# A change to a kernel

A Trainium2 kernel in Tile. Each change is traced through the code before it is run; then its result is given, and at the end why.

## The inputs

From the reference program:

~~~python
kernel_name = 'mk_adj_resnorm_d4_adj_128_351ec7'
~~~

The reference program's inputs, by name, type and shape:

~~~text
x: float32 [4096, 128]
adj: float32 [4096, 4096]
L0_gnn_W: float32 [128, 128]
L0_gnn_a: float32 [256, 1]
L1_gnn_W0: float32 [3, 128, 256]
L1_gnn_b0: float32 [256]
L1_gnn_W1: float32 [3, 256, 128]
L1_gnn_b1: float32 [128]
L2_gnn_weight: float32 [128, 128]
L2_gnn_att_src: float32 [1, 4, 32]
L2_gnn_att_dst: float32 [1, 4, 32]
L2_gnn_bias: float32 [128]
L3_gnn_W_self: float32 [128, 128]
L3_gnn_W_neigh: float32 [128, 128]
~~~

## The kernel

This version passes the check below. Parts that the changes do not touch are left out, as marked.

~~~python
from collections import deque
from contextlib import ExitStack
import numpy as np
import concourse.bass as bass
import concourse.tile as tile
from concourse import mybir
from concourse.masks import make_identity
from concourse._compat import with_exitstack
F32 = mybir.dt.float32
BF16 = mybir.dt.bfloat16
I32 = mybir.dt.int32
AF = mybir.ActivationFunctionType
ALU = mybir.AluOpType
AX = mybir.AxisListType
PSUM = bass.MemoryType.PSUM
P = 128
IB = 512
TB = IB // P
WB = 2 * IB
OWN = 704
LN_EPS = 1e-5
# ... lines 22 to 25 left out
def adj_resnorm_d4(ctx: ExitStack, tc: tile.TileContext, x_in, xT_in, adj, adjT, w0g, w0gT, a0, w1a, b1a,
                   w1b, b1b, w2, w2T, att_src, att_dst, b2, w3s, w3n, out):
    nc = tc.nc
    N, F = x_in.shape
    NT = N // P
    NB = N // IB
    NW = N // WB
    HID = w1a.shape[2]
    HH = HID // P
    H = att_src.shape[1]
    FO = F // H
    const = ctx.enter_context(tc.tile_pool(name="const", bufs=1))
    state = ctx.enter_context(tc.tile_pool(name="state", bufs=1))
    small = ctx.enter_context(tc.tile_pool(name="small", bufs=3))
    def load_const(src, shape, name):
        t = const.tile(shape, F32, name=name)
        nc.scalar.dma_start(t, src)
        return t
    x = state.tile([P, NT, F], F32, name="x")
    xT = state.tile([P, N], F32, name="xT")
    W0T = load_const(w0gT, [P, F], "W0T")
    A0 = load_const(a0, [P, 2], "A0")
    W0 = load_const(w0g, [P, F], "W0")
    for g in range(NB):
        nc.scalar.dma_start(xT[:, g * IB:(g + 1) * IB], xT_in[:, g * IB:(g + 1) * IB])
    B1A = load_const(b1a, [P, HH], "B1A")
    B1B = load_const(b1b, [P, 1], "B1B")
    W2 = load_const(w2, [P, F], "W2")
    ATS = load_const(att_src.rearrange("o h f -> (h f) o"), [P, 1], "ATS")
    ATD = load_const(att_dst.rearrange("o h f -> (h f) o"), [P, 1], "ATD")
    B2R = load_const(b2.to_broadcast([P, F]), [P, F], "B2R")
    W2S = const.tile([P, F + H], F32, name="W2S")
    nc.scalar.dma_start(W2S[:, 0:F], w2T)
    W3 = const.tile([P, 2, F], F32, name="W3")
    nc.scalar.dma_start(W3[:, 0, :], w3n)
# ... lines 61 to 67 stand in the diff
    mv = const.tile([P, NT, 2], F32, name="mv")
    es = const.tile([P, NT, H], F32, name="es")
# ... lines 70 to 75 stand in the diff
        return t
    def transpose4(pool, name, src):
        p = pool.tile([P, TB, P], F32, name=name)
        for k in range(TB):
            nc.tensor.transpose(p[:, k, :], src(k), ident)
        return p
    def stats(r, t):
        st = small.tile([P, 6], F32, name="st")
        nc.vector.bn_stats(st, r)
        nc.vector.bn_aggr(mv[:, t, :], st)
    def normalize(r, g):
        tb = slice(g * TB, (g + 1) * TB)
        s = small.tile([P, TB], F32, name="rstd")
        nc.vector.tensor_scalar_add(s, mv[:, tb, 1], LN_EPS)
        nc.scalar.activation(s, s, AF.Sqrt)
        nc.vector.reciprocal(s, s)
        for k in range(TB):
            nc.vector.tensor_scalar(r[:, k, :], r[:, k, :], mv[:, g * TB + k, 0:1], s[:, k:k + 1],
                                    op0=ALU.subtract, op1=ALU.mult)
    def normalize_x(g, pool, name):
        normalize(x[:, g * TB:(g + 1) * TB, :], g)
        p = transpose4(pool, name, lambda k: x[:, g * TB + k, :])
        nc.scalar.copy(xT[:, g * IB:(g + 1) * IB], p.rearrange("p k i -> p (k i)"))
    def layer0_general(ps_acc, ps_tr, ps_mm):
        nc.scalar.dma_start(xT, xT_in)
        nc.scalar.dma_start(x, x_in.rearrange("(t p) f -> p t f", p=P))
        with tc.tile_pool(name="g0", bufs=1) as l0:
            hw = state.tile([P, NT, F], F32, name="hw", tag="v")
            ep = l0.tile([P, N], F32, name="ep")
            em = l0.tile([P, N], F32, name="em")
            with tc.tile_pool(name="g0a", bufs=2) as l0a, tc.tile_pool(name="g0ld", bufs=4) as ld:
                u = l0a.tile([P, NT, 2], F32, name="u", bufs=1)
                for g in range(NB):
                    blk = slice(g * IB, (g + 1) * IB)
# ... lines 110 to 113 left out
                    pn = ps_mm.tile([P, TB, F], F32, name="pmm")
# ... lines 115 to 134 left out
                for ib in range(NB):
# ... lines 136 to 150 left out
                    for s, e in ((0, ep), (1, em)):
                        pb = ps_mm.tile([P, IB], F32, name="pmm")
                        nc.tensor.matmul(pb, sel[:, s, :], parts, start=True, stop=True)
                        blk = e[:, ib * IB:(ib + 1) * IB]
# ... lines 155 to 162 left out
            with tc.tile_pool(name="g0r", bufs=2) as l0r:
# ... lines 164 to 193 left out
    def layer0(ld, ps_acc, ps_tr, ps_mm):
        with tc.tile_pool(name="l0", bufs=1) as l0, tc.tile_pool(name="l0w", bufs=2) as l0w, \
                tc.tile_pool(name="l0k", bufs=3) as l0k, \
                tc.tile_pool(name="ps_den", bufs=2, space=PSUM) as ps_den:
# ... lines 198 to 203 left out
            e = l0.tile([P, NT], F32, name="e")
            xe = l0.tile([P, NT], F32, name="xe")
            den = l0.tile([P, NT], F32, name="den")
            bad = l0.tile([P, NB * NB + 2], F32, name="bad")
# ... lines 208 to 210 left out
            for col in range(2):
                nc.vector.tensor_reduce(sel[:, col:col + 1],
                                        ident.rearrange("p (q c) -> p q c", q=4)[:, :, 3 * col:3 * col + 3],
                                        AX.XY, ALU.add)
            def split3(dst, col, v):
                for part in range(3):
                    nc.vector.tensor_copy(dst[:, :, col + part], v)
                    if part < 2:
                        nc.vector.tensor_sub(v, v, dst[:, :, col + part])
            WA = l0.tile([P, F + 2], F32, name="WA")
            pw = ps_mm.tile([P, 2], F32, name="pmm")
            nc.tensor.matmul(pw, W0T, A0, start=True, stop=True)
            nc.vector.tensor_copy(WA[:, 0:F], W0)
            nc.vector.tensor_copy(WA[:, F:F + 2], pw)
            for g in range(NB):
                tb = slice(g * TB, (g + 1) * TB)
                for half in range(2):
                    two = slice(g * TB + 2 * half, g * TB + 2 * half + 2)
                    pn = ps_mm.tile([P, 2, F + 2], F32, name="pmm")
                    for k in range(2):
                        t = g * TB + 2 * half + k
                        nc.tensor.matmul(pn[:, k, :], xT[:, t * P:(t + 1) * P], WA, start=True, stop=True)
# ... lines 233 to 238 stand in the diff
                return pos
            def edge_sums(pe, pos, j, wgt, first, last):
                for k in range(TB):
                    nc.tensor.matmul(pe[32 * k:32 * k + 32, :], wgt[:, j * TB + k, :], pos[:, k, :],
                                     start=first, stop=last)
            def columns(parts):
                pc = ps_tr.tile([P, TB, 2], F32, name="ptr")
                for k in range(TB):
                    nc.tensor.matmul(pc[:, k, :], parts[:, k * P:(k + 1) * P], sel, start=True, stop=True)
                return pc
            def product(p, j, a, first, last):
                for k in range(TB):
                    nc.tensor.matmul(p, hw[:, j * TB + k, :], a[:, k, :], start=first and k == 0,
                                     stop=last and k == TB - 1)
            def diagonal(i, p, pe, a, pos):
                product(p, i, a, i == 0, True)
                edge_sums(pe, pos, i, xp, True, True)
                nc.scalar.copy(numT[:, i * IB:(i + 1) * IB], p)
                nc.scalar.copy(edges[:, i * IB:(i + 1) * IB], pe)
            def add(i, p, pe):
                for acc, part in ((numT, p), (edges, pe)):
                    blk = acc[:, i * IB:(i + 1) * IB]
                    nc.vector.tensor_add(blk, part, blk)
            def above(i, kept):
                p = ps_acc.tile([P, IB], F32, name="pacc")
                pe = ps_mm.tile([P, IB], F32, name="pmm")
                for n, (j, a) in enumerate(kept):
# ... lines 266 to 268 left out
            rest = None
            kept = {}
            for i in range(NB):
                tb = slice(i * TB, (i + 1) * TB)
# ... lines 273 to 312 left out
                rest = (i, p, pe, own, pos)
# ... lines 314 to 318 left out
            def finish(i):
                tb = slice(i * TB, (i + 1) * TB)
                nc.vector.tensor_add(den[:, tb], columns(edges[:, i * IB:(i + 1) * IB])[:, :, 1], den[:, tb])
                z = small.tile([P, TB], F32, name="z")
                nc.vector.tensor_scalar_max(z, den[:, tb], 1e-27)
                nc.vector.reciprocal(z, z)
                nc.vector.scalar_tensor_tensor(z, den[:, tb], 0.0, z, op0=ALU.is_gt, op1=ALU.mult)
                q = transpose4(ps_tr, "ptr", lambda k: numT[:, (i * TB + k) * P:(i * TB + k + 1) * P])
                for k in range(TB):
                    t = i * TB + k
                    nc.vector.scalar_tensor_tensor(x[:, t, :], q[:, k, :], z[:, k:k + 1], x[:, t, :],
                                                   op0=ALU.mult, op1=ALU.add)
                    stats(x[:, t, :], t)
                normalize_x(i, ps_tr, "ptr")
            finished = []
            todo = []
            late = [lambda: diagonal(*rest), lambda: above(NB - 3, kept[NB - 3]), lambda: above(NB - 2, kept[NB - 2])]
            late_done = [[NB - 1], [NB - 3], [NB - 2]]
            for i in range(NB - 3):
                p = None
                for j in range(i + 3, NB):
                    a = chunk(ld, adjT, i, j)
# ... lines 341 to 343 left out
                    edge_sums(pe, masks(a), j, xp, j == i + 3, j == NB - 1)
                    product(p, j, a, j == i + 3, j == NB - 1)
                    if i == 0 and j == i + 3:
                        late.pop(0)()
                        todo += late_done.pop(0)
                    elif todo:
                        finished.append(todo.pop(0))
                        finish(finished[-1])
                add(i, p, pe)
                todo.append(i)
                if late:
                    late.pop(0)()
                    todo += late_done.pop(0)
            for i in todo:
                finish(i)
                finished.append(i)
            total = small.tile([P, 2], F32, name="total")
            nc.vector.tensor_reduce(total[:, 0:1], bad, AX.X, ALU.add)
            nc.vector.tensor_scalar(total[:, 1:2], total[:, 0:1], 0.0, None, op0=ALU.not_equal)
            pb = ps_mm.tile([1, 2], F32, name="pmm")
            nc.tensor.matmul(pb, ones, total, start=True, stop=True)
            nc.vector.tensor_copy(flag, pb[:, 1:2])
        return finished
# ... lines 367 to 373 stand in the diff
                if not usual:
                    layer0_general(ps_acc, ps_tr, ps_mm)
                    finished = list(range(NB))
# ... lines 377 to 387 stand in the diff
                W1B = l1h.tile([P, 3 * HH, F], F32, name="W1B")
                nc.scalar.dma_start(W1B, w1b.rearrange("k (h p) f -> p (k h) f", p=P))
                def elu(dst, p, bias):
                    r = l1w.tile([P, IB], F32, name="elu_r")
                    n = l1w.tile([P, IB], F32, name="elu_n")
                    nc.scalar.activation(r, p, AF.Relu, bias=bias)
                    nc.vector.tensor_scalar(n, p, bias, 0.0, op0=ALU.add, op1=ALU.min)
                    nc.scalar.activation(n, n, AF.Exp)
                    nc.vector.scalar_tensor_tensor(dst, n, -1.0, r, op0=ALU.add, op1=ALU.add)
                def propagate(stationary, order=range(NB), beside=None):
                    for ib in range(NB):
                        p = ps_acc.tile([P, IB], F32, name="pacc")
                        for n, c in enumerate(order):
                            a = chunk(ld, adjT, ib, c)
                            for k in range(TB):
                                nc.tensor.matmul(p, stationary(c * TB + k), a[:, k, :], start=n == 0 and k == 0,
                                                 stop=n == NB - 1 and k == TB - 1)
                            if beside and n == 0:
# ... lines 406 to 412 stand in the diff
                w2x = l1h.tile([P, HH, F], F32, name="w2x")
                nc.vector.tensor_scalar_mul(w2x, W1B[:, 2 * HH:3 * HH, :], 2.0)
                for ib, blk, p in propagate(lambda jt: x[:, jt, :], finished):
                    nc.scalar.copy(t1T[:, blk], p)
                    q = transpose4(ps_tr, "ptr", lambda k: t1T[:, (ib * TB + k) * P:(ib * TB + k + 1) * P])
                    nc.vector.tensor_copy(t1[:, ib * TB:(ib + 1) * TB, :], q)
                v = state.tile([P, NT, F], F32, name="v")
                for ib, blk, p in propagate(lambda jt: t1[:, jt, :]):
                    t2T = l1w.tile([P, IB], F32, name="t2T")
                    nc.vector.scalar_tensor_tensor(t2T, p, 2.0, xT[:, blk], op0=ALU.mult, op1=ALU.subtract)
                    for hh in range(HH):
                        ph = ps_mm.tile([P, IB], F32, name="pmm")
                        for k, r in enumerate((xT[:, blk], t1T[:, blk], t2T)):
                            nc.tensor.matmul(ph, W1A[:, k, hh * P:(hh + 1) * P], r, start=k == 0, stop=k == 2)
                        elu(hT[:, hh, blk], ph, B1A[:, hh:hh + 1])
                    q = ps_tr.tile([P, TB, F], F32, name="ptr")
                    for k in range(TB):
                        for hh in range(HH):
                            nc.tensor.matmul(q[:, k, :], hT[:, hh, (ib * TB + k) * P:(ib * TB + k + 1) * P],
# ... lines 432 to 438 stand in the diff
                for ib, blk, p in propagate(lambda jt: v[:, jt, :], beside=times_w1):
                    lvT = l1w.tile([P, IB], F32, name="t2T")
                    nc.scalar.copy(lvT, p)
                    q = transpose4(ps_tr, "ptr", lambda k: lvT[:, k * P:(k + 1) * P])
                    nc.vector.tensor_copy(w[:, ib * TB:(ib + 1) * TB, :], q)
                    ph = ps_mm.tile([P, IB], F32, name="pmm")
                    for hh in range(HH):
                        nc.tensor.matmul(ph, wd[:, hh, :], hT[:, hh, blk], start=hh == 0, stop=hh == HH - 1)
                    nc.scalar.copy(h0T[:, blk], ph)
            ps_d = enter(name="ps_d", bufs=1, space=PSUM)
            ps_nd = enter(name="ps_nd", bufs=1, space=PSUM)
            ps_p = enter(name="ps_p", bufs=1, space=PSUM)
# ... lines 451 to 474 stand in the diff
                    for k in range(2):
                        t = ib * TB + 2 * half + k
                        nc.tensor.matmul(pn[:, k, :], xT[:, t * P:(t + 1) * P], W2S, start=True, stop=True)
                    nc.scalar.activation(cs[:, two, :], pn[:, :, F:F + H], AF.Exp, scale=0.2)
                    nc.scalar.activation(es[:, two, :], pn[:, :, F:F + H], AF.Exp, scale=0.8)
                    for k in range(2):
# ... lines 481 to 498 stand in the diff
                def __init__(self, mp, hp):
                    self.mp, self.hp = mp, hp
                    self.E = lambda nt, h: es[:, nt, 2 * hp + h:2 * hp + h + 1]
                def squares(self, nt, l2w, bufs):
                    if nt % 2 == 0:
                        self.a2 = ld.tile([P, 2, WB], F32, name="chunk")
                        nc.sync.dma_start(self.a2, adj[self.mp, nt // 2])
                    a = self.a2[:, nt % 2, :]
                    sq = l2w.tile([P, OWN], F32, name="sq", bufs=bufs)
                    nc.scalar.activation(sq, a[:, 0:OWN], AF.Square)
                    if self.hp == 1:
                        junk = l2w.tile([P, WB], BF16, name="junk")
                        nc.scalar.activation(junk, a, AF.Copy, accum_out=deg[:, nt, self.mp:self.mp + 1])
                    return a, sq
                def targets(self):
                    self.D = []
                    for h in range(2):
                        d = ps_d.tile([P, 2, IB], F32, name=f"d{h}")
                        for mb in range(2):
                            nc.tensor.matmul(d[:, mb, :], selD[:, 2 * self.hp + h, :],
                                             dv[:, self.mp * WB + mb * IB:self.mp * WB + (mb + 1) * IB],
                                             start=True, stop=True)
                        self.D.append(d.rearrange("p b i -> p (b i)"))
                def step(self, nt, l2w, bufs, a, sq):
                    E, D = self.E, self.D
                    tau = l2w.tile([P, 2, WB], F32, name="tau", bufs=bufs[0])
                    tau2 = l2w.tile([P, 2, WB], F32, name="tau2", bufs=bufs[1])
                    nc.vector.scalar_tensor_tensor(tau[:, 0, :], D[0], E(nt, 0), a, op0=ALU.max, op1=ALU.mult)
                    nc.gpsimd.tensor_tensor(tau2[:, 0, OWN:WB], tau[:, 0, OWN:WB], a[:, OWN:WB], ALU.mult)
                    nc.vector.scalar_tensor_tensor(tau2[:, 0, 0:OWN], D[0][:, 0:OWN], E(nt, 0), sq,
                                                   op0=ALU.max, op1=ALU.mult)
                    nc.vector.scalar_tensor_tensor(tau[:, 1, :], D[1], E(nt, 1), a, op0=ALU.max, op1=ALU.mult)
                    nc.gpsimd.tensor_tensor(tau2[:, 1, :], tau[:, 1, :], a, ALU.mult)
                    return tau, tau2
                def product(self, is_den, nt, r):
                    if nt == 0 and is_den:
                        self.den = ps_nd.tile([P, IB], F32, name="den")
                    elif nt == 0:
                        self.num = ps_nd.tile([P, IB], F32, name="num")
                    acc = self.den if is_den else self.num
                    for h in range(2):
                        for mb in range(2):
                            q = 32 * (2 * h + mb)
                            nc.tensor.matmul(acc[q:q + 32, :], weights(nt, 2 * self.hp + h, is_den),
# ... lines 543 to 549 stand in the diff
                    yield
                    rd = small.tile([P, TB, 4], F32, name="rd")
                    nc.vector.reciprocal(rd, q.rearrange("p k (g f) -> p k g f", f=FO)[:, :, :, 0])
                    yield
                    q = transpose4(ps_x, "px", lambda k: self.nd[:, 0, k * P:(k + 1) * P])
                    yield
                    z = l2w.tile([P, TB, 2, 2, FO], F32, name="z")
                    nc.vector.tensor_mul(z.rearrange("p k h b f -> p (k h b) f"),
                                         q.rearrange("p k (g f) -> p (k g) f", f=FO),
                                         rd.rearrange("p k g -> p (k g)")[:, :, None].to_broadcast([P, TB * 4, FO]))
                    for mb in range(2):
                        xb = x[:, (2 * self.mp + mb) * TB:(2 * self.mp + mb + 1) * TB,
                               2 * self.hp * FO:(2 * self.hp + 2) * FO].rearrange("p k (h f) -> p k h f", f=FO)
                        eng = nc.vector if (self.mp, self.hp) == (NW - 1, H // 2 - 1) else nc.gpsimd
                        eng.tensor_tensor(xb, z[:, :, :, mb, :], xb, ALU.add)
# ... lines 565 to 600 stand in the diff
                    blk = slice(ib * IB, (ib + 1) * IB)
                    last = mp == NW - 1
                    p = (ps_nd.tile([P, IB], F32, name="num") if last and ib % 2 else ps_p.tile([P, IB], F32, name="pp"))
                    for c in range(2):
                        a = chunk(ld, adjT, ib, 2 * mp + c)
                        for k in range(TB):
                            nc.tensor.matmul(p, y[:, (2 * mp + c) * TB + k, :], a[:, k, :],
                                             start=c == 0 and k == 0, stop=c == 1 and k == TB - 1)
                            yield c == 1 and k == TB - 1
                    if mp == 0:
                        nc.scalar.copy(acc3[:, blk], p)
                    else:
                        nc.vector.tensor_add(acc3[:, blk], p, acc3[:, blk])
                    if last:
                        layer3_out(ib)
# ... lines 616 to 622 stand in the diff
                                                   op0=ALU.mult, op1=ALU.add)
# ... lines 624 to 677 stand in the diff
                        if r is not None or queue[0].gi_frame is not None:
# ... lines 679 to 730 stand in the diff
                    one(pieces)
            for _ in layer3_product(NW - 1):
                pass
    network(True)
    with tc.If(nc.values_load(flag[0:1, 0:1], min_val=0, max_val=P) != 0):
        network(False)
def kernel(x, adj, L0_gnn_W, L0_gnn_a, L1_gnn_W0, L1_gnn_b0, L1_gnn_W1, L1_gnn_b1, L2_gnn_weight,
           L2_gnn_att_src, L2_gnn_att_dst, L2_gnn_bias, L3_gnn_W_self, L3_gnn_W_neigh):
    import concourse.bacc as bacc
    from concourse.bass_utils import run_bass_kernel_spmd
    x, adj = np.asarray(x), np.asarray(adj)
    def blocks(v, rows, cols):
        return v.reshape(v.shape[0] // rows, rows // P, P, v.shape[1] // cols, cols).transpose(3, 0, 2, 1, 4)
    column_blocks = lambda v: np.asarray(v).reshape(-1, P).T
    host = {
        "x": x, "xT": x.T, "adj": blocks(adj, 2 * P, 2 * IB), "adjT": blocks(adj.T, IB, IB),
# ... lines 747 to 753 left out
    for name, value in host.items():
        v = np.ascontiguousarray(value)
        arrays[f"in_{name}"] = v
        args.append(nc.dram_tensor(f"in_{name}", v.shape, mybir.dt.from_np(v.dtype), kind="ExternalInput").ap())
    args.append(nc.dram_tensor("out_0", x.shape, mybir.dt.from_np(x.dtype), kind="ExternalOutput").ap())
# ... lines 759 to 762 left out
~~~

## The check

Each version is built for the chip and then run in the instruction-level simulator with its race detector on. The run must end, and the outputs must be finite and agree with the reference within bounds. A version can fail by a data race, a semaphore race, a deadlock, NaN or inf, wrong values, a read of memory that it has not written, or a refusal by the build. The simulator fills memory that was never written with NaN and refuses most reads of bytes that still belong to an earlier tile. Tile gives a tile its slot at its first write; tiles of one tag take their slots in the order in which the code first writes them, while other ready work may be reordered; a deadlock over slots is found when the kernel is built.

## Change 1, to the kernel above

~~~diff
--- before.py
+++ after.py
@@ -61,7 +61,6 @@
     nc.scalar.dma_start(W3[:, 1, :], w3s)
     ident = const.tile([P, P], F32, name="ident")
     make_identity(nc, ident)
-    nc.gpsimd.tensor_tensor(W3[:, 1, :], W3[:, 1, :], ident, ALU.add)
     ones = const.tile([P, 1], F32, name="ones")
     nc.vector.memset(ones, 1.0)
     rdeg = const.tile([P, NT], F32, name="rdeg")
@@ -70,6 +69,31 @@
     cs = const.tile([P, NT, H], F32, name="cs")
     deg = const.tile([P, NT, NW], F32, name="deg")
     flag = const.tile([1, 1], I32, name="flag")
+    WD = const.tile([P, 96], F32, name="WD")
+    selD = const.tile([96, H, P], BF16, name="selD")
+    def later_constants(psum, name):
+        with tc.tile_pool(name="setup", bufs=1) as pool:
+            att = pool.tile([P, 2, H], F32, name="att")
+            nc.vector.memset(att, 0.0)
+            for h in range(H):
+                hp = slice(h * FO, (h + 1) * FO)
+                nc.vector.tensor_copy(att[hp, 0, h:h + 1], ATS[hp, :])
+                nc.vector.tensor_copy(att[hp, 1, h:h + 1], ATD[hp, :])
+            nc.vector.memset(WD, 0.0)
+            pw = psum.tile([P, 2, H], F32, name=name)
+            nc.tensor.matmul(pw, W2, att.rearrange("p s h -> p (s h)"), start=True, stop=True)
+            nc.vector.tensor_copy(W2S[:, F:F + H], pw[:, 0, :])
+            for part in range(3):
+                nc.vector.tensor_copy(WD[:, 32 * part:32 * part + H], pw[:, 1, :])
+            rows = pool.tile([96, H], F32, name="rows")
+            nc.vector.tensor_reduce(rows, ident[0:96, :].rearrange("p (q c) -> p c q", q=4)[:, 0:H, 0:3], AX.X, ALU.add)
+            nc.vector.tensor_copy(selD, rows[:, :, None].to_broadcast([96, H, P]))
+            nc.vector.tensor_tensor(W3[:, 1, :], W3[:, 1, :], ident, ALU.add)
+            mean = pool.tile([P, P], F32, name="mean")
+            nc.vector.memset(mean, 1.0 / F)
+            pw = psum.tile([P, 2 * F], F32, name=name)
+            nc.tensor.matmul(pw, mean, W3.rearrange("p s f -> p (s f)"), start=True, stop=True)
+            nc.vector.tensor_sub(W3.rearrange("p s f -> p (s f)"), W3.rearrange("p s f -> p (s f)"), pw)
     def chunk(pool, src, ib, c, name="chunk"):
         t = pool.tile([P, TB, IB], F32, name=name)
         nc.sync.dma_start(t, src[ib, c])
@@ -233,6 +257,7 @@
                     nc.vector.tensor_copy(u[:, two, :], pn[:, :, F:F + 2])
                     nc.scalar.copy(hw[:, two, :], pn[:, :, 0:F])
                 split3(both[:, tb, :], 0, u[:, tb, 0])
+            later_constants(ps_mm, "pmm")
             def masks(a):
                 pos = l0w.tile([P, TB, IB], BF16, name="pos", bufs=4)
                 nc.vector.tensor_scalar(pos, a, 0.0, None, op0=ALU.is_gt)
@@ -367,7 +392,6 @@
     def network(usual):
         with ExitStack() as whole:
             enter = lambda **kw: whole.enter_context(tc.tile_pool(reuse_waits="tile", **kw))
-            l1_pools = ExitStack()
             with ExitStack() as first, ExitStack() as l1h_pool:
                 ps_acc, ps_tr, ps_mm = [first.enter_context(tc.tile_pool(name=n, bufs=2, space=PSUM, reuse_waits="tile"))
                                         for n in ("ps_acc", "ps_tr", "ps_mm")]
@@ -377,11 +401,8 @@
                 ld = enter(name="ld", bufs=6)
                 if usual:
                     finished = layer0(ld, ps_acc, ps_tr, ps_mm)
-                l2f = enter(name="l2f", bufs=1)
                 dv = state.tile([96, N], BF16, name="dv")
-                selD = state.tile([96, H, P], BF16, name="selD")
-                l1 = l1_pools.enter_context(tc.tile_pool(name="l1", bufs=1, reuse_waits="tile"))
-                l1w = l1_pools.enter_context(tc.tile_pool(name="l1w", bufs=2, reuse_waits="tile"))
+                l1w = enter(name="l1w", bufs=2)
                 l1h = l1h_pool.enter_context(tc.tile_pool(name="l1h", bufs=1, reuse_waits="tile"))
                 W1A = l1h.tile([P, 3, HID], F32, name="W1A")
                 nc.scalar.dma_start(W1A, w1a.rearrange("k p f -> p k f"))
@@ -406,7 +427,7 @@
                                 beside(p, ib)
                         yield ib, slice(ib * IB, (ib + 1) * IB), p
                 t1 = state.tile([P, NT, F], F32, name="t1", tag="yn")
-                t1T = l1.tile([P, N], F32, name="t1T", tag="t1T")
+                t1T = l1h.tile([P, N], F32, name="t1T")
                 hT = l1h.tile([P, HH, N], F32, name="hT")
                 wd = l1h.tile([P, HH, F], F32, name="wd")
                 nc.vector.tensor_sub(wd, W1B[:, 0:HH, :], W1B[:, 2 * HH:3 * HH, :])
@@ -432,7 +453,7 @@
                                              w2x[:, hh, :], start=hh == 0, stop=hh == HH - 1)
                     nc.vector.tensor_copy(v[:, ib * TB:(ib + 1) * TB, :], q)
                 w = state.tile([P, NT, F], F32, name="w", tag="yn")
-                h0T = l1.tile([P, N], F32, name="h0T", tag="t1T")
+                h0T = xT
                 def times_w1(p, ib):
                     for hh in range(HH):
                         nc.tensor.matmul(p, W1B[:, HH + hh, :], hT[:, hh, ib * IB:(ib + 1) * IB], start=False, stop=False)
@@ -451,24 +472,24 @@
             ps_x = enter(name="ps_x", bufs=1, space=PSUM)
             hc = state.tile([P, NT, H, FO], F32, name="hc", tag="v")
             y = xT.rearrange("p (t f) -> p t f", f=F)
-            att = l1.tile([P, 2, H], F32, name="att")
-            nc.vector.memset(att, 0.0)
-            for h in range(H):
-                hp = slice(h * FO, (h + 1) * FO)
-                nc.vector.tensor_copy(att[hp, 0, h:h + 1], ATS[hp, :])
-                nc.vector.tensor_copy(att[hp, 1, h:h + 1], ATD[hp, :])
-            WD = l1.tile([P, 96], F32, name="WD")
-            nc.vector.memset(WD, 0.0)
-            pw = ps_x.tile([P, 2, H], F32, name="px")
-            nc.tensor.matmul(pw, W2, att.rearrange("p s h -> p (s h)"), start=True, stop=True)
-            nc.vector.tensor_copy(W2S[:, F:F + H], pw[:, 0, :])
-            for part in range(3):
-                nc.vector.tensor_copy(WD[:, 32 * part:32 * part + H], pw[:, 1, :])
-            rows = small.tile([96, H], F32, name="rows")
-            nc.vector.tensor_reduce(rows, ident[0:96, :].rearrange("p (q c) -> p c q", q=4)[:, 0:H, 0:3], AX.X, ALU.add)
-            nc.vector.tensor_copy(selD, rows[:, :, None].to_broadcast([96, H, P]))
-            def sources_and_targets(ib):
+            l2w = enter(name="l2w", bufs=1)
+            def block_end(ib, p):
                 blk = slice(ib * IB, (ib + 1) * IB)
+                tb = slice(ib * TB, (ib + 1) * TB)
+                oT = l1w.tile([P, IB], F32, name="t2T")
+                nc.vector.tensor_add(oT, p, h0T[:, blk])
+                elu(oT, oT, B1B)
+                yield
+                q = transpose4(ps_x, "px", lambda k: oT[:, k * P:(k + 1) * P])
+                nc.vector.tensor_add(x[:, tb, :], q, x[:, tb, :])
+                for t in range(ib * TB, (ib + 1) * TB):
+                    stats(x[:, t, :], t)
+                normalize(x[:, tb, :], ib)
+                yield
+                q = transpose4(ps_x, "px", lambda k: x[:, ib * TB + k, :])
+                nc.scalar.copy(xT[:, blk], q.rearrange("p k i -> p (k i)"))
+                nc.gpsimd.tensor_tensor(x[:, tb, :], x[:, tb, :], B2R[:, None, :].to_broadcast([P, TB, F]), ALU.add)
+                yield
                 for half in range(2):
                     two = slice(ib * TB + 2 * half, ib * TB + 2 * half + 2)
                     pn = ps_x.tile([P, 2, F + H], F32, name="px")
@@ -481,18 +502,22 @@
                         t = ib * TB + 2 * half + k
                         nc.vector.tensor_mul(hc[:, t], pn[:, k, 0:F].rearrange("p (h f) -> p h f", f=FO),
                                              cs[:, t, :][:, :, None].to_broadcast([P, H, FO]))
+                    yield
+            def block_targets(ib):
+                blk = slice(ib * IB, (ib + 1) * IB)
                 pd = ps_x.tile([96, IB], F32, name="px")
                 nc.tensor.matmul(pd, WD, xT[:, blk], start=True, stop=True)
                 d = l1w.tile([96, IB], F32, name="elu_r")
                 nc.scalar.activation(d, pd, AF.Exp, scale=-0.8)
-                nc.vector.tensor_copy(dv[:, blk], d)
+                nc.scalar.copy(dv[:, blk], d)
+                yield
                 nc.vector.tensor_sub(d, d, dv[:, blk])
-                nc.vector.tensor_copy(dv[32:64, blk], d[32:64, :])
-                nc.vector.tensor_copy(dv[64:96, blk], d[64:96, :])
+                nc.scalar.copy(dv[32:64, blk], d[32:64, :])
+                nc.scalar.copy(dv[64:96, blk], d[64:96, :])
+                yield
                 nc.vector.tensor_sub(d[64:96, :], d[64:96, :], dv[64:96, blk])
-                nc.vector.tensor_copy(dv[64:96, blk], d[64:96, :])
-                tb = slice(ib * TB, (ib + 1) * TB)
-                nc.gpsimd.tensor_tensor(x[:, tb, :], x[:, tb, :], B2R[:, None, :].to_broadcast([P, TB, F]), ALU.add)
+                nc.scalar.copy(dv[64:96, blk], d[64:96, :])
+                yield
             def weights(nt, head, den):
                 return cs[:, nt, head:head + 1].to_broadcast([P, FO]) if den else hc[:, nt, head, :]
             class Heads:
@@ -543,7 +568,7 @@
                                              r[:, h, mb * IB:(mb + 1) * IB], start=nt == 0, stop=nt == NT - 1)
                     if nt == NT - 1:
                         if is_den:
-                            self.nd = l2f.tile([P, 2, IB], F32, name="nd")
+                            self.nd = l2w.tile([P, 2, IB], F32, name="nd")
                         nc.scalar.copy(self.nd[:, int(is_den), :], acc)
                 def finish(self):
                     q = transpose4(ps_x, "px", lambda k: self.nd[:, 1, k * P:(k + 1) * P])
@@ -565,36 +590,29 @@
                     yield
             def layer3_blocks(mp):
                 yield
-                s, m = [small.tile([P, 2 * TB], F32, name=n) for n in ("rstd2", "mean2")]
-                tb = slice(2 * mp * TB, (2 * mp + 2) * TB)
+                s = small.tile([P, 2 * TB], F32, name="rstd2")
                 for j in range(2):
-                    for t in range((2 * mp + j) * TB, (2 * mp + j + 1) * TB):
-                        stats(x[:, t, :], t)
-                    if j == 0:
-                        yield
-                nc.vector.tensor_scalar_add(s, mv[:, tb, 1], LN_EPS)
-                nc.scalar.activation(s, s, AF.Sqrt)
-                yield
-                nc.vector.reciprocal(s, s)
-                nc.vector.scalar_tensor_tensor(m, mv[:, tb, 0], -1.0, s, op0=ALU.mult, op1=ALU.mult)
-                for j in range(2):
-                    for k in range(j * TB, (j + 1) * TB):
-                        r = x[:, 2 * mp * TB + k, :]
-                        nc.scalar.activation(r, r, AF.Identity, bias=m[:, k:k + 1], scale=s[:, k:k + 1])
-                    yield
-                for j in (2 * mp, 2 * mp + 1):
-                    q = transpose4(ps_x, "px", lambda k: x[:, j * TB + k, :])
+                    b = 2 * mp + j
+                    q = transpose4(ps_x, "px", lambda k: x[:, b * TB + k, :])
                     xb = l2w.tile([P, TB, P], F32, name="xb")
                     nc.scalar.copy(xb, q)
+                    for t in range(b * TB, (b + 1) * TB):
+                        stats(x[:, t, :], t)
+                    sj = s[:, j * TB:(j + 1) * TB]
+                    nc.vector.tensor_scalar_add(sj, mv[:, b * TB:(b + 1) * TB, 1], LN_EPS)
+                    nc.scalar.activation(sj, sj, AF.Sqrt)
                     yield
+                    nc.vector.reciprocal(sj, sj)
                     for half in range(2):
-                        two = slice(j * TB + 2 * half, j * TB + 2 * half + 2)
                         q = ps_x.tile([P, 2, 2, F], F32, name="px")
                         for k in range(2):
                             nc.tensor.matmul(q[:, k].rearrange("p s f -> p (s f)"), xb[:, 2 * half + k, :],
                                              W3.rearrange("p s f -> p (s f)"), start=True, stop=True)
-                        nc.scalar.copy(y[:, two, :], q[:, :, 0, :])
-                        nc.scalar.copy(x[:, two, :], q[:, :, 1, :])
+                        for k in range(2):
+                            t = b * TB + 2 * half + k
+                            scale = sj[:, 2 * half + k:2 * half + k + 1]
+                            nc.scalar.activation(y[:, t, :], q[:, k, 0, :], AF.Copy, scale=scale)
+                            nc.scalar.activation(x[:, t, :], q[:, k, 1, :], AF.Copy, scale=scale)
                         yield
             def layer3_product(mp):
                 for ib in range(NB):
@@ -616,7 +634,7 @@
                     yield True
             def layer3_out(ib):
                 q = transpose4(ps_x, "px", lambda k: acc3[:, (ib * TB + k) * P:(ib * TB + k + 1) * P])
-                o = l2w.tile([P, TB, F], F32, name="o", bufs=2)
+                o = l2w.tile([P, TB, F], F32, name="o", tag="tau", bufs=3)
                 for k in range(TB):
                     t = ib * TB + k
                     nc.vector.scalar_tensor_tensor(o[:, k, :], q[:, k, :], rdeg[:, t:t + 1], x[:, t, :],
@@ -624,54 +642,16 @@
                     stats(o[:, k, :], t)
                 normalize(o, ib)
                 nc.scalar.dma_start(out[ib * IB:(ib + 1) * IB, :].rearrange("(k p) f -> p k f", p=P), o)
-            with tc.tile_pool(name="l2a", bufs=1, reuse_waits="tile") as l2a:
-                def first_steps():
-                    heads = Heads(0, 0)
-                    heads.targets()
-                    late = None
-                    for nt in range(NT):
-                        tau, tau2 = heads.step(nt, l2a, (2, 2), *heads.squares(nt, l2a, 2))
-                        heads.product(True, nt, tau)
-                        if late:
-                            heads.product(False, *late)
-                        late = nt, tau2
-                        yield
-                    heads.product(False, *late)
-                    yield heads
-                first_pass = first_steps()
-                ready = done = 0
-                for ib in range(NB):
-                    blk = slice(ib * IB, (ib + 1) * IB)
-                    tb = slice(ib * TB, (ib + 1) * TB)
-                    p = ps_p.tile([P, IB], F32, name="pp")
-                    for c in range(NB):
-                        a = chunk(ld, adjT, ib, c)
-                        for k in range(TB):
-                            nc.tensor.matmul(p, w[:, c * TB + k, :], a[:, k, :], start=c == 0 and k == 0,
-                                             stop=c == NB - 1 and k == TB - 1)
-                        if ib >= 2 and done < ready and (c % 2 or ready - done > TB):
-                            next(first_pass)
-                            done += 1
-                    oT = l1w.tile([P, IB], F32, name="t2T")
-                    nc.vector.tensor_add(oT, p, h0T[:, blk])
-                    elu(oT, oT, B1B)
-                    q = transpose4(ps_x, "px", lambda k: oT[:, k * P:(k + 1) * P])
-                    nc.vector.tensor_add(x[:, tb, :], q, x[:, tb, :])
-                    for t in range(ib * TB, (ib + 1) * TB):
-                        stats(x[:, t, :], t)
-                    normalize_x(ib, ps_x, "px")
-                    sources_and_targets(ib)
-                    ready += TB
-                for heads in first_pass:
-                    pass
-            l1_pools.close()
-            l2w = enter(name="l2w", bufs=1)
             acc3 = state.tile([P, N], F32, name="acc3", tag="yn")
             with tc.manual_schedule(engines={mybir.EngineType.PE, mybir.EngineType.DVE, mybir.EngineType.Activation,
                                              mybir.EngineType.Pool}):
-                chains = deque([heads.finish()])
+                chains = deque()
                 pieces = deque()
-                credit = rate = 0.0
+                behind = deque()
+                passes = [Heads(mp, hp) for mp in range(NW) for hp in range(H // 2)]
+                todo = deque((heads, nt) for heads in passes for nt in range(NT))
+                ahead = passes[0].squares(0, l2w, 3)
+                credit = 0.0
                 def one(queue):
                     while queue:
                         r = next(queue[0], None)
@@ -679,52 +659,71 @@
                             return r
                         queue.popleft()
                     return True
-                def start_product(mp, rest):
-                    nonlocal rate
+                def start_product(mp):
                     pieces.append(layer3_product(mp))
-                    rate = rest
                     return
                     yield
-                steps = [(mp, hp, nt) for mp in range(NW) for hp in range(H // 2) for nt in range(NT)][NT:]
-                passes = {(mp, hp): Heads(mp, hp) for mp in range(NW) for hp in range(H // 2)}
-                ahead = passes[steps[0][:2]].squares(0, l2w, 3)
-                behind = deque()
-                for s, (mp, hp, nt) in enumerate(steps):
-                    heads = passes[mp, hp]
+                def products():
+                    if len(behind) > 1:
+                        heads, nt, tau, _ = behind[-2]
+                        heads.product(True, nt, tau)
+                    if len(behind) > 2:
+                        heads, nt, _, tau2 = behind.popleft()
+                        heads.product(False, nt, tau2)
+                        if nt == NT - 1:
+                            chains.append(heads.finish())
+                            if heads.hp == H // 2 - 1:
+                                chains.append(layer3_blocks(heads.mp))
+                                chains.append(start_product(heads.mp))
+                def step():
+                    nonlocal ahead
+                    heads, nt = todo.popleft()
                     if nt == 0:
                         heads.targets()
-                    a, sq = ahead
-                    tau, tau2 = heads.step(nt, l2w, (3, 4), a, sq)
-                    if s + 1 < len(steps):
-                        ahead = passes[steps[s + 1][:2]].squares(steps[s + 1][2], l2w, 3)
+                    tau, tau2 = heads.step(nt, l2w, (3, 3), *ahead)
+                    if todo:
+                        ahead = todo[0][0].squares(todo[0][1], l2w, 3)
                     behind.append((heads, nt, tau, tau2))
-                    if len(behind) > 1:
-                        before = behind[-2]
-                        before[0].product(True, before[1], before[2])
-                    if len(behind) > 2:
-                        before = behind.popleft()
-                        before[0].product(False, before[1], before[3])
-                        if before[1] == NT - 1:
-                            b = before[0]
-                            chains.append(b.finish())
-                            if b.hp == H // 2 - 1:
-                                chains.append(layer3_blocks(b.mp))
-                                chains.append(start_product(b.mp, 1.3))
-                    credit = min(credit + rate, 2.0)
+                    products()
+                ready = 0
+                for ib in range(NB):
+                    early = ib == 1
+                    p = ps_nd.tile([P, IB], F32, name="num") if early else ps_p.tile([P, IB], F32, name="pp")
+                    for c in range(NB):
+                        a = chunk(ld, adjT, ib, c)
+                        for k in range(TB):
+                            nc.tensor.matmul(p, w[:, c * TB + k, :], a[:, k, :], start=c == 0 and k == 0,
+                                             stop=c == NB - 1 and k == TB - 1)
+                        if c == NB - 1:
+                            chains.append(block_end(ib, p))
+                            if ib < NB - 1:
+                                chains.append(block_targets(ib))
+                        one(chains)
+                        if c == 4:
+                            ready = ib * TB
+                        if (c in (1, 3, 5, 6, 7) if ib > 2 else (ib, c) == (2, 7)) and                                 len(passes) * NT - len(todo) < min(ready, NT - 2 * TB):
+                            step()
+                while chains:
+                    one(chains)
+                    step()
+                chains.append(block_targets(NB - 1))
+                while todo:
+                    step()
+                    credit = min(credit + 1.3, 2.0) if pieces else 0.0
                     while credit >= 1.0:
                         credit -= 1.0
                         if one(pieces):
                             credit = 0.0
                     one(chains)
-                before = behind.popleft()
-                before[0].product(False, before[1], before[3])
-                before = behind.popleft()
-                before[0].product(True, before[1], before[2])
-                before[0].product(False, before[1], before[3])
+                heads, nt, _, tau2 = behind.popleft()
+                heads.product(False, nt, tau2)
+                heads, nt, tau, tau2 = behind.popleft()
+                heads.product(True, nt, tau)
+                heads.product(False, nt, tau2)
                 nc.vector.tensor_reduce(rdeg, deg, AX.X, ALU.add)
                 nc.vector.tensor_scalar_max(rdeg, rdeg, 1.0)
                 nc.vector.reciprocal(rdeg, rdeg)
-                for chain in (before[0].finish(), layer3_blocks(NW - 1)):
+                for chain in (heads.finish(), layer3_blocks(NW - 1)):
                     for _ in chain:
                         one(pieces)
                 while pieces:
~~~

### Trace

1. The diff in order.
 - The Pool add on `W3` goes. `WD`, `selD` (const) and `later_constants` arrive, called in `layer0` with `ps_mm`, tag `pmm`.
 - `l2f`, `l1`, `l2a` go. `l1w` stays open, `t1T` moves to `l1h`, and `h0T = xT`.
 - Block work becomes the generators `block_end` and `block_targets`. Some `dv` copies move to ScalarE.
 - `nd` moves to `l2w`, and `o` takes tag `tau`.
 - `layer3_blocks` folds the layer norm into `W3`.
 - The `w` product loop moves inside `manual_schedule`, with new `step`, `products` and chain pacing. `tau2` goes from 4 bufs to 3, and `num` serves block 1.

2. Sizes: `c == 4` and `(1, 3, 5, 6, 7)` fit NB = 8, so N = 4096, NT = 32, NW = 4. F = P = 128, and `hp` in 0..1 with 32-row quadrants gives H = 4, FO = 32.

3. Are the constants written before use, and once? `att`, `WD`, `W2S[:, F:F + H]`, `rows` and `selD` are all filled in `later_constants`, in the usual `layer0`, before any later reader. `network(False)` skips `layer0`, so `W3` is not centred twice, and it finds the const tiles filled by the first network. `mean` holds 1/128, so `pw` is the column mean of each `W3` column. `pw` is 2·128·4 = 1024 bytes, inside one 2 KiB bank.

4. Is the folded norm right? x·(W − 1·colmean) = x·W − mean(x)·colsum(W), and the scale by 1/std per node follows. `sj` has nodes on partitions, as does `q`. The identity is added to `W3[:, 1, :]` before centring, so the residual carries the normalized value. `stats(x[:, t, :], t)` and the `xb` transposes read `x` before `activation(x[:, t, :], ...)` overwrites it. The values agree.

5. Is `activation(..., AF.Copy, scale=scale)` with a PSUM input legal? The Trainium skill says that an ACTIVATE takes scale as an immediate or a per-partition pointer, and that operands may lie in SBUF or PSUM. `scale` is a [P, 1] fp32 slice and the outputs are SBUF. No bias pointer is passed.

6. Does `h0T = xT` destroy live data? The t2 loop reads `xT[:, blk]` in both the `t2T` and `ph` lines, before the `v` propagate writes `h0T[:, blk]`. In `block_end`, `tensor_add(oT, p, h0T[:, blk])` is in piece 1 and the `xT[:, blk]` copy in piece 3. Other blocks' columns are untouched. `y` first writes after both mp = 0 passes, long past `block_targets(7)`. Closed.

7. Chain pacing. `block_end` has five yields and `block_targets` three. For block 0, piece 1 runs at ib = 0, c = 7. Pieces 2–5 run at ib = 1, c = 0–3, and targets at c = 4, 5, 6. At c = 7 the exhausted generator is popped and `block_end(1)` piece 1 runs. That is eight pieces per eight trips, so no backlog builds.

8. Are PSUM slots freed before the next first write? `pp` of block 0 is read at its own c = 7, and `num` of block 1 likewise. Block 2 takes `pp` again, and the last read of each `pp` precedes the next block's first matmul. The heads' `num` begins at the third step, in ib = 3. Each `px` tile in the two block generators is consumed before the yield that follows it. `finish` holds `q` over a yield, but chains run one after another, and `layer3_out` runs only for the last mp, after `finish`. Closed.

9. Does a step read `es` or `dv` too early? The first step is at (2, 7), with `ready` = 8. `dv` blocks 0 and 1 are complete, block 1's last copy falling at (2, 6). At ib = 3, c = 1 and 3 give steps 1 and 2; at c = 4 `ready` is 12, and `es` block 2 finished at c = 3. After ib = 6 the count is 1 + 20 = 21; ib = 7 takes nt 21, 22, 23 and stops at NT − 2·TB = 24. In `while chains`, block 7's pieces 2–5 pair with nt 24–27, then the pop pairs with nt 28. Tile 28's `es` was written in piece 4. Tiles 30 and 31 follow piece 5. `hc` and `cs` are read by lagging products. Closed.

10. Can slots deadlock? When `step` writes a new `tau2`, `behind` holds two entries, so three slots suffice; `tau` needs fewer. `nd` has one slot, but `finish` runs in a few of the next 32 trips. The first `a2` is held from before the loop until nt = 1 in ib = 3, across many `chunk` tiles. Would those stall behind it? Tile takes a free slot from the pool; with `ld` at 6, up to two `a2` tiles leave four for chunks, each consumed by PE in code order. No circular wait appears.

11. Space in the late phase, in bytes per partition.
 - State: 4·16384 + 8192 = 73728. `ld`: 49152.
 - `l2w`: 24576 + 24576 + 8448 + 2048 + 4096 + 2048 + 2048 = 67840. `l1w`: 12288.
 - Const is about 7680, small about 960. The total is about 211648, against about 208 KiB.

 The old late phase also had 80128 for its `l2w` and `l2f`, so growth is the 384 of `WD` less the small tiles removed. In `layer0` the growth is under 1 KiB of setup tiles plus `WD`, and `selD` only changes pool. The `layer0` total needs lines left out.

12. Target splitting: `d` subtracts the rounded `dv`, then partitions 64–95 subtract the second part. The order is the old one, with ScalarE copying SBUF to SBUF from quadrant starts. `d` lives in one `elu_r` slot until its last use, before the next `elu`.

13. Tail: two entries remain in `behind`, nt 30 and nt 31. The code issues num 30, den 31, num 31. `acc3` first writes after all `w` reads. `o` in tag `tau` fits an 8 KiB slot after the last `tau` is consumed.

14. No fault was found. The riskiest new access is the early `E(nt, h)` and `dv` read, closed by `ready = ib * TB` at c = 4 after the eight-piece chain. Remaining doubt lies in the tight space and the long-held `a2`. The forecast is a pass.

Verdict before the run: it passes the check (chance of passing: 77 in 100).

### Result

The version passed the check. It also gave the right result on a Trainium2 chip.

## Why change 1 passed

A near version read memory that it had not written, or went out of bounds:

~~~text
RuntimeError: Attempt to read data for sbuf tensor dv_2038 (id: 335) accessed memory that's uninitialized
~~~

From that version to this one:

~~~diff
--- before.py
+++ after.py
@@ -702,5 +702,5 @@
                         if c == 4:
                             ready = ib * TB
-                        if ib >= 2 and c % 2 and len(passes) * NT - len(todo) < ready:
+                        if (c in (1, 3, 5, 6, 7) if ib > 2 else (ib, c) == (2, 7)) and                                 len(passes) * NT - len(todo) < min(ready, NT - 2 * TB):
                             step()
                 while chains:
~~~

The likeliest break is the first `step()`. At nt = 0 it calls `heads.targets()`, which for mp = 0 reads `dv` columns 0 to 1023, that is blocks 0 and 1 together. Block 1's columns come only from `block_targets(1)`. One chain piece runs per trip: `block_end(1)` takes (1,7) and (2,0) to (2,3), and the three pieces of `block_targets(1)` fall at (2,4), (2,5) and (2,6). The guard `(ib, c) == (2, 7)` puts the first read after the last of these copies, since `one(chains)` also precedes `step()` in a trip.

The near version differs only in its guard, `ib >= 2 and c % 2 and len(passes) * NT - len(todo) < ready`. At (2,1) `ready` is already 4, set at (1,4), and the count is 0. `targets()` therefore ran three trips before block 1's first `dv` copy. The message names uninitialized `dv_2038`; the read of columns 512 to 1023 is likely the one, as the message does not give the range.

The rule, from the code and the message: a read placed in code order ahead of the first writer of its bytes finds bytes that its tile has not written. `ready` counts source tiles (`es`), not the two target blocks that `targets()` needs.

The trace in hindsight. The forecast was right. Step 9 decided it, with "block 1's last copy falling at (2, 6)" ahead of the first step at (2, 7); recounted, its counts of 21, 24 and 29 steps hold.

Step 14 is false where it says the `dv` read is "closed by `ready = ib * TB` at c = 4". The near version has that same line and failed; `(ib, c) == (2, 7)` closes the `dv` read.

The space sum of step 11 recounts to 203008 plus const and small. Its `layer0` part rests on left-out lines. The pass settles the doubts over space and the long-held `a2`.

To carry over. When work is interleaved by generators and counters, check that the counter gating a consumer covers every buffer its first trip reads; here `ready` covered `es` tiles, while `targets()` needed two whole blocks of `dv`.
